# A change to a kernel

A Trainium2 kernel in Tile for eight cores. Each change is traced through the code before it is run; then its result is given, and at the end why.

## The inputs

From the reference program:

~~~python
kernel_name = 'mk_recurrent_d1_jaxref_r8_319757'
~~~

The reference program's inputs, by name, type and shape, before any split over the cores:

~~~text
L0_attn_x: bfloat16 [16, 256, 128]
L0_attn_W_re0: bfloat16 [128, 64]
L0_attn_b_re0: bfloat16 [64]
L0_attn_W_im0: bfloat16 [128, 64]
L0_attn_b_im0: bfloat16 [64]
L0_attn_W_re1: bfloat16 [128, 64]
L0_attn_b_re1: bfloat16 [64]
L0_attn_W_im1: bfloat16 [128, 64]
L0_attn_b_im1: bfloat16 [64]
L0_attn_W_gate: bfloat16 [128, 128]
L0_attn_b_gate: bfloat16 [128]
L0_ffn_Wg: bfloat16 [128, 8]
L0_ffn_bg: bfloat16 [8]
L0_ffn_W1: bfloat16 [8, 128, 512]
L0_ffn_W2: bfloat16 [8, 512, 128]
L0_ffn_W3: bfloat16 [8, 128, 512]
~~~

## The kernel

This version passes the check below.

~~~python
import ml_dtypes
import numpy as np
from concourse import bass, dve_ops, mybir
from concourse.libnrt import (
    PhysicalAddress,
    get_dma_mask_from_physical,
    logical_to_physical_core_id,
)
AF = mybir.ActivationFunctionType
OP = mybir.AluOpType
AX = mybir.AxisListType
BF = mybir.dt.bfloat16
F16 = mybir.dt.float16
F32 = mybir.dt.float32
I32 = mybir.dt.int32
U16 = mybir.dt.uint16
ET = mybir.EngineType
E, D, H = 8, 128, 512
CAP = 256
BIG = 3.38e38
RND16 = 1.5 * 2.0 ** 27
R_SC = (0.999, 0.9)
TH_SC = (0.01, 1.0)
PADC = 264
GRP = ((0, 2), (2, 4), (4, 6), (6, 8))
def input_shard_spec():
    return {"L0_attn_x": (("core_a", "core_b", "hbm"), None, None)}
def _scan_consts():
    p = np.arange(128)
    out = np.zeros((128, 4, 3, 128))
    for s in range(2):
        r, th = R_SC[s], TH_SC[s]
        for i, d in enumerate((-1, 0, 1)):
            k = 2 * (p[None, :] - p[:, None]) + d
            mag = np.where(k >= 0, 0.5 * (1 - r) * r ** np.maximum(k, 0), 0.0)
            out[:, 2 * s, i] = mag * np.cos(th * k)
            out[:, 2 * s + 1, i] = -mag * np.sin(th * k)
    tt = out.reshape(128, -1).astype(ml_dtypes.bfloat16)
    full = tt.astype(np.float64).reshape(128, 4, 3, 128)
    cum = np.stack([full[:, :, 1] + full[:, :, 0], full[:, :, 2] + full[:, :, 1]]).sum(1)
    return tt, cum.transpose(1, 0, 2).reshape(4, 256).astype(ml_dtypes.bfloat16)
def kernel(tc, ins, outs):
    nc = tc.nc
    out = outs[0]
    P = "L0_attn_"
    x = ins[P + "x"]
    tt_c, cum_c = _scan_consts()
    tt_d = nc.inline_tensor(tt_c, name="k_scan")
    cum_d = nc.inline_tensor(cum_c, name="k_cum")
    pe, act, dve, pool, sp = nc.tensor, nc.scalar, nc.vector, nc.gpsimd, nc.sync
    with (
        tc.sbuf_pool(name="sb", bufs=1) as sb,
        tc.sbuf_pool(name="wk", bufs=5) as wk,
        tc.psum_pool(name="psa", bufs=3) as psA,
        tc.psum_pool(name="psb", bufs=3) as psB,
        tc.psum_pool(name="psy", bufs=1) as psY,
        tc.psum_pool(name="psx", bufs=1) as psX,
    ):
        x_sb = sb.tile([128, 4, 128], BF, name="x_sb")
        recv = [sb.tile([128, 8, 256], BF, name=f"recv{h}") for h in range(2)]
        ctx = tc.manual_schedule(engines={ET.PE, ET.Activation, ET.DVE, ET.Pool})
        ctx.__enter__()
        zero = sb.tile([128, 512], BF, name="zero")
        dve.memset(zero[:], 0.0)
        dif_i = sb.tile([128, 128], I32, name="dif_i")
        pool.iota(dif_i[:], [[1, 128]], base=0, channel_multiplier=-1)
        tie = sb.tile([128, 4, E], I32, name="tie")
        pool.iota(tie[:], [[0, 4], [-1, E]], base=7, channel_multiplier=0)
        e2_i = sb.tile([128, 4, E], I32, name="e2_i")
        pool.iota(e2_i[:], [[0, 4], [2, E]], base=0, channel_multiplier=0)
        eb_i = sb.tile([128, 16], I32, name="eb_i")
        pool.iota(eb_i[:], [[0, 2], [256, E]], base=0, channel_multiplier=0)
        val_i = sb.tile([128, 8], I32, name="val_i")
        pool.iota(val_i[:], [[256, 2], [0, 2], [128, 2]], base=0, channel_multiplier=1)
        it_i = sb.tile([128, 128], I32, name="it_i")
        pool.iota(it_i[:], [[0, 8], [1, 16]], base=0, channel_multiplier=0)
        col_i = sb.tile([128, 128], I32, name="col_i")
        pool.iota(col_i[:], [[16, 128]], base=0, channel_multiplier=0)
        blk_i = sb.tile([128, 8], I32, name="blk_i")
        pool.iota(blk_i[:], [[-16, 8]], base=0, channel_multiplier=1)
        cntp = sb.tile([128, 2, 16], F32, name="cntp")
        pre1 = sb.tile([128, 2, 16], F32, name="pre1")
        pre2 = sb.tile([128, 2, 16], F32, name="pre2")
        for tl in (cntp, pre1, pre2):
            pool.memset(tl[:, :, 0:8], 0.0)
        eye = sb.tile([128, 128], BF, name="eye")
        dve.tensor_scalar(eye[:], dif_i[:], 0.0, None, OP.is_equal)
        cen = sb.tile([128, 128], BF, name="cen")
        dve.tensor_scalar(cen[:], dif_i[:], 0.0, 1.0 / 128, OP.is_equal, OP.subtract)
        low = sb.tile([128, 128], BF, name="low")
        dve.tensor_scalar(low[:], dif_i[:], 0.0, None, OP.is_gt)
        one = sb.tile([128, 128], BF, name="one")
        dve.memset(one[:], 1.0)
        eb = sb.tile([128, 4 * E], BF, name="eb")
        dve.tensor_copy(eb[:], e2_i[:].rearrange("p a b -> p (a b)"))
        m75 = sb.tile([128, 4 * E], BF, name="m75")
        dve.memset(m75[:], -7.5 / 128)
        eb75 = sb.tile([128, 16], F32, name="eb75")
        dve.tensor_scalar(eb75[:], eb_i[:], 7.5, None, OP.subtract)
        val = sb.tile([128, 8], F32, name="val")
        dve.tensor_copy(val[:], val_i[:])
        it16 = sb.tile([128, 128], F16, name="it16")
        dve.tensor_scalar(it16[:], it_i[:], 7.5, None, OP.subtract)
        col16 = sb.tile([128, 128], F16, name="col16")
        dve.tensor_copy(col16[:], col_i[:])
        blk_f = sb.tile([128, 8], I32, name="blk_f")
        dve.tensor_scalar(blk_f[:], blk_i[:], 4, None, OP.arith_shift_right)
        sel_i = sb.tile([128, 128], I32, name="sel_i")
        dve.tensor_scalar(sel_i[:], dif_i[:], 15, None, OP.bitwise_and)
        blk = sb.tile([128, 8], F32, name="blk")
        dve.tensor_scalar(blk[:], blk_f[:], 0.0, None, OP.is_equal)
        sel = sb.tile([128, 128], F16, name="sel")
        dve.tensor_scalar(sel[:], sel_i[:], 0.0, None, OP.is_equal)
        eye, cen, low, one = eye[:], cen[:], low[:], one[:]
        it16, col16 = it16[:], col16[:]
        with tc.collective(
            replica_groups=[list(range(8))], shared_outs=[r[:] for r in recv], sems=2
        ) as cc:
            sp.dma_start(
                out=x_sb[:].rearrange("p (b c) d -> p b (c d)", c=2),
                in_=x.rearrange("b (p c) d -> p b (c d)", c=2),
            )
            act.preload_act_table_set("sqrt_and_others")
            wg = sb.tile([128, E], BF, name="wg")
            act.dma_start(out=wg[:], in_=ins["L0_ffn_Wg"][:, :])
            bg = sb.tile([128, E], BF, name="bg")
            act.dma_start(out=bg[:], in_=ins["L0_ffn_bg"][:].partition_broadcast(128))
            wb = sb.tile([128, 4, 64], BF, name="wb")
            bb = sb.tile([128, 2, 64], BF, name="bb")
            pool.memset(bb[:], 0.0)
            cum = sb.tile([128, 2, 128], BF, name="cum")
            pool.memset(cum[:], 0.0)
            names = ("re0", "im0", "re1", "im1")
            for i, nm in enumerate(names):
                pool.dma_start(out=wb[:, i, :], in_=ins[P + "W_" + nm][:, :])
            w1 = sb.tile([128, E, H], BF, name="w1")
            w3 = sb.tile([128, E, H], BF, name="w3")
            w2 = sb.tile([128, E, 4, D], BF, name="w2")
            W1, W3 = (ins["L0_ffn_" + k].rearrange("e d h -> d e h") for k in ("W1", "W3"))
            W2 = ins["L0_ffn_W2"].rearrange("e (p j) d -> p e j d", j=4)
            tt = sb.tile([128, 4, 384], BF, name="tt")
            wgate = sb.tile([128, 128], BF, name="wgate")
            bgate = sb.tile([128, 128], BF, name="bgate")
            pool.memset(bgate[:], 0.0)
            def load_w(lo, hi):
                sl = slice(lo, hi)
                sp.dma_start(out=w1[:, sl], in_=W1[:, sl])
                sp.dma_start(out=w3[:, sl], in_=W3[:, sl])
                sp.dma_start(out=w2[:, sl], in_=W2[:, sl])
            load_w(0, 1)
            load_w(1, 2)
            load_w(2, 4)
            for i, nm in enumerate(names):
                sp.dma_start(out=bb[i:i + 1, i // 2, :], in_=ins[P + "b_" + nm][:].unsqueeze(0))
            load_w(4, 6)
            sp.dma_start(out=tt[:].rearrange("p a b -> p (a b)"), in_=tt_d[:, :])
            sp.dma_start(out=cum[0:4].rearrange("p a b -> p (a b)"), in_=cum_d[:, :])
            load_w(6, 8)
            sp.dma_start(out=wgate[:], in_=ins[P + "W_gate"][:, :])
            sp.dma_start(out=bgate[0:1], in_=ins[P + "b_gate"][:].unsqueeze(0))
            rpe = [pe.shape_register(i) for i in range(16)]
            ract = [[act.shape_register(2 * (i % 8) + k) for k in range(2)] for i in range(16)]
            ryo = [[act.shape_register(16 + 2 * (i % 8) + k) for k in range(2)] for i in range(16)]
            rdve = [[dve.shape_register(2 * i + k) for k in range(2)] for i in range(16)]
            kpe = [pe.to_reg(1)]
            kact = [act.to_reg(v) for v in (1, 2, CAP, PADC, 0)]
            kdve = [dve.to_reg(v) for v in (1, 2, CAP, PADC)]
            why = "counts of at most 256 tokens and their prefix sums, by construction"
            def load(row, eng, mx, mn):
                return nc.values_load_multi_w_load_instructions(
                    row[0:1, :], engines=(eng,), min_val=mn, max_val=mx,
                    skip_runtime_bounds_check_because=why)[1]
            def shapes(eng, regs, k, cnt, lo_, hi_):
                for i in range(lo_, hi_, 2):
                    eng.move_shape(regs[i] + regs[i + 1],
                                   [[(k[0], cnt[j]), (s, k[1]), (k[0], k[0]), (k[0], k[0])]
                                    for j in (i, i + 1) for s in k[2:4]])
            def shapes_y(lo_, hi_):
                k = kact
                for i in range(lo_, hi_, 2):
                    act.move_shape(ryo[i] + ryo[i + 1],
                                   [[(k[0], nact[j]), (st_, k[1]), (k[0], k[0]), (k[0], k[0])]
                                    for j in (i, i + 1) for st_ in (k[4], oact[j])])
            eps = sb.tile([128, 1], F32, name="eps")
            dve.memset(eps[:], 1e-5)
            idx = [sb.tile([128, 4, 34], U16, name=f"idx{b}") for b in range(2)]
            idy = [sb.tile([128, 34], U16, name=f"idy{b}") for b in range(2)]
            yall = [sb.tile([128, 1024], BF, name=f"yall{b}") for b in range(2)]
            y_ps = psY.tile([128, 2, CAP], F32, name="y_ps")
            def warm(n_):
                for k in range(n_):
                    pe.matmul(y_ps[:].rearrange("p a b -> p (a b)"), zero[:, 0:128], zero[:])
            warm(4)
            for b in range(2):
                pool.memset(idx[b][:, :, 32:34], 0)
                pool.memset(idy[b][:, 32:34], 0)
            ps_xt = psB.tile([128, 512], BF, name="ps_xt", tag="B")
            for c in range(4):
                pe.transpose(ps_xt[:, c * 128:(c + 1) * 128], x_sb[:, c, :], eye)
            ps_wg = psB.tile([128, E], F32, name="ps_wg", tag="B")
            pe.matmul(ps_wg[:], cen, wg[:])
            xt = sb.tile([128, 512], BF, name="xt")
            warm(2)
            for i in range(2):
                act.copy(xt[:, i * 256:(i + 1) * 256], ps_xt[:, i * 256:(i + 1) * 256])
            st = sb.tile([128, 4, 6], F32, name="st")
            mv = sb.tile([128, 4, 2], F32, name="mv")
            wghl = sb.tile([128, 2, E], BF, name="wghl")
            for c in range(3):
                dve.bn_stats(st[:, c, :], x_sb[:, c, :])
            dve.tensor_copy(wghl[:, 0, :], ps_wg[:])
            dve.bn_stats(st[:, 3, :], x_sb[:, 3, :])
            dve.tensor_tensor(wghl[:, 1, :], ps_wg[:], wghl[:, 0, :], OP.subtract)
            for c in range(4):
                dve.bn_aggr(mv[:, c, :], st[:, c, :])
            ps_l = psX.tile([128, 4, E], F32, name="ps_l", tag="X")
            for c in range(4):
                for k in range(2):
                    pe.matmul(ps_l[:, c, :], xt[:, c * 128:(c + 1) * 128], wghl[:, k, :],
                              start=(k == 0), stop=(k == 1))
            sd = sb.tile([128, 4, 1], F32, name="sd")
            act.activation(sd[:], mv[:, :, 1:2], AF.Sqrt, bias=eps[:])
            act.preload_act_table_set("silu_and_others")
            rstd = sb.tile([128, 4, 1], F32, name="rstd")
            dve.reciprocal(rstd[:], sd[:])
            nmr = sb.tile([128, 2], F32, name="nmr")
            xn = sb.tile([128, 4, 128], BF, name="xn")
            for c in range(2):
                pool.tensor_scalar(xn[:, c, :], x_sb[:, c, :], mv[:, c, 0:1], rstd[:, c, :],
                                   OP.subtract, OP.mult)
            l0 = sb.tile([128, 4, E], F32, name="l0")
            dve.tensor_tensor(l0[:], ps_l[:], rstd[:].to_broadcast([128, 4, E]), OP.mult)
            dve.scalar_tensor_tensor(nmr[:], mv[:, 2:4, 0], -1.0, rstd[:, 2:4, 0], OP.mult, OP.mult)
            for c in range(2, 4):
                act.activation(xn[:, c, :], x_sb[:, c, :], AF.Identity, bias=nmr[:, c - 2:c - 1],
                               scale=rstd[:, c, :])
            l1 = sb.tile([128, 4, E], F32, name="l1")
            dve.tensor_tensor(l1[:], l0[:], bg[:].unsqueeze(1).to_broadcast([128, 4, E]), OP.add)
            lg = sb.tile([128, 4, E], F32, name="lg")
            dve.scalar_tensor_tensor(lg[:].bitcast(I32), l1[:].bitcast(I32), -8, tie[:],
                                     OP.bitwise_and, OP.bitwise_or)
            m8 = sb.tile([128, 4, 8], F32, name="m8")
            for c in range(4):
                dve.max(m8[:, c, :], lg[:, c, :])
            mk = sb.tile([128, 4, E], BF, name="mk")
            dve.tensor_tensor(mk[:], lg[:], m8[:, :, 1:2].to_broadcast([128, 4, E]), OP.is_ge)
            ps_r = psB.tile([128, 4, E], F32, name="ps_r", tag="B")
            warm(5)
            pe.matmul(ps_r[:].rearrange("p c e -> p (c e)"), one, eb[:], start=True, stop=False)
            pe.matmul(ps_r[:].rearrange("p c e -> p (c e)"), one, m75[:], start=False, stop=False)
            pe.matmul(ps_r[:].rearrange("p c e -> p (c e)"), low,
                      mk[:].rearrange("p c e -> p (c e)"), start=False, stop=False)
            mk4 = mk[:].rearrange("p (b c) e -> p b c e", c=2)
            pe.matmul(ps_r[:].rearrange("p (b c) e -> p b c e", c=2)[:, :, 1, :], one,
                      mk4[:, :, 0, :], start=False, stop=True)
            ps_c = psX.tile([128, 2, E], F32, name="ps_c", tag="X")
            for c in range(2):
                pe.matmul(ps_c[:], one, mk4[:, :, c, :], start=(c == 0), stop=(c == 1))
            warm(1)
            dm = sb.tile([128, 4], F32, name="dm")
            dve.tensor_tensor(dm[:], m8[:, :, 0], m8[:, :, 1], OP.subtract)
            th = sb.tile([128, 4], F32, name="th")
            act.activation(th[:], dm[:], AF.Tanh, scale=0.5)
            oh = sb.tile([128, 2, 4, E], BF, name="oh")
            dve.tensor_tensor(
                oh[:], lg[:].unsqueeze(1).to_broadcast([128, 2, 4, E]),
                m8[:, :, 0:2].rearrange("p q k -> p k q").unsqueeze(3).to_broadcast([128, 2, 4, E]),
                OP.is_equal)
            pr = sb.tile([128, 2, 4, E], F32, name="pr")
            dve.tensor_tensor(pr[:], oh[:], ps_r[:].unsqueeze(1).to_broadcast([128, 2, 4, E]), OP.mult)
            act.copy(cntp[:, :, 8:16], ps_c[:])
            nrow = sb.tile([1, 16], U16, name="nrow")
            dve.tensor_scalar(nrow[:].rearrange("p (b e) -> p b e", b=2), ps_c[0:1], 1.0, None, OP.max)
            pos = sb.tile([128, 8], F32, name="pos")
            dve.tensor_reduce(pos[:], pr[:].rearrange("p k q e -> p (k q) e"), AX.X, OP.add)
            wt = sb.tile([128, 2, 4], F32, name="wt")
            dve.tensor_scalar(wt[:, 0, :], th[:], 0.5, 0.5, OP.mult, OP.add)
            hi = sb.tile([128, 8], F32, name="hi")
            dve.tensor_scalar(hi[:], pos[:], RND16, RND16, OP.add, OP.subtract)
            dve.tensor_scalar(wt[:, 1, :], th[:], -0.5, 0.5, OP.mult, OP.add)
            lo = sb.tile([128, 8], F32, name="lo")
            dve.tensor_tensor(lo[:], pos[:], hi[:], OP.subtract)
            av = sb.tile([128, 8, 128], F16, name="av")
            ob = sb.tile([128, 8, 128], F16, name="ob")
            obc = sb.tile([128, 2, 2, 32], F16, name="obc")
            xw = sb.tile([128, 2, 4, 128], BF, name="xw")
            xwt = [sb.tile([128, 512], BF, name=f"xwt{b}") for b in range(2)]
            xs = [[sb.tile([128, 516], BF, name=f"xs{b}{g}") for g in range(4)] for b in range(2)]
            def weigh(b, eng, c, k):
                q = 2 * b + c
                if eng is act:
                    act.activation(xw[:, k, q, :], xn[:, q, :], AF.Copy, scale=wt[:, k, q:q + 1])
                else:
                    eng.tensor_scalar(xw[:, k, q, :], xn[:, q, :], wt[:, k, q:q + 1], None, OP.mult)
            def weigh_t(b, pool_=psX, tag="X"):
                ps = pool_.tile([128, 2, 2, 128], BF, name="ps_xw", tag=tag)
                for c in range(2):
                    for k in range(2):
                        pe.transpose(ps[:, k, c, :], xw[:, k, 2 * b + c, :], eye)
                return ps
            KC = ((0, 0), (0, 1), (1, 0), (1, 1))
            def kq(b, k, c):
                return k * 4 + 2 * b + c
            def put(b, lo_, hi_, ps):
                dve.tensor_copy(idx[b][:, lo_:hi_, 0:32], ps[:].rearrange("p (g w) -> p g w", w=32))
            def index_a(b, sel_=KC):
                for k, c in sel_:
                    q = kq(b, k, c)
                    dve.tensor_scalar(av[:, q, :], it16, lo[:, q:q + 1], None, OP.is_equal)
            def index_b(b, lo_, hi_, sel_=KC):
                cs_ = slice(lo_ * 32, hi_ * 32)
                for k, c in sel_:
                    q = kq(b, k, c)
                    dve.tensor_scalar(ob[:, q, cs_], col16[:, cs_], hi[:, q:q + 1], val[:, q:q + 1],
                                      OP.is_equal, OP.mult)
            def index_m(b, lo_, hi_, pool_=psX, tag="X"):
                ps = pool_.tile([128, (hi_ - lo_) * 32], F32, name="ps_i", tag=tag)
                cs_ = slice(lo_ * 32, hi_ * 32)
                for n_, (k, c) in enumerate(KC):
                    q = kq(b, k, c)
                    pe.matmul(ps[:], av[:, q, :], ob[:, q, cs_], start=(n_ == 0), stop=(n_ == 3))
                return ps
            def gather(b, lo_, hi_):
                for g in range(lo_, hi_):
                    pool.indirect_copy(xs[b][g][:], xwt[b][:], idx[b][:, g, 0:33], True)
            obq = obc[:].rearrange("p k c w -> p (k c) w")
            q0 = lambda t: t[:].rearrange("p (k b c) -> p k b c", k=2, b=2)[:, :, 0, :]
            dve.tensor_tensor(obc[:], col16[:, 0:32].unsqueeze(1).unsqueeze(1).to_broadcast([128, 2, 2, 32]),
                              q0(hi).unsqueeze(3).to_broadcast([128, 2, 2, 32]), OP.is_equal)
            weigh(0, pool, 0, 1)
            weigh(0, act, 0, 0)
            weigh(0, act, 1, 0)
            weigh(0, act, 1, 1)
            weigh(1, pool, 0, 0)
            weigh(1, pool, 0, 1)
            index_a(0)
            dve.tensor_tensor(obc[:], obc[:], q0(val).unsqueeze(3).to_broadcast([128, 2, 2, 32]), OP.mult)
            ndve = load(nrow, ET.DVE, CAP, 1)
            shapes(dve, rdve, kdve, ndve, 0, 4)
            ps_xn = psB.tile([128, 512], BF, name="ps_xn", tag="B")
            for c in range(4):
                pe.transpose(ps_xn[:, c * 128:(c + 1) * 128], xn[:, c, :], eye)
            xnt = sb.tile([128, 512], BF, name="xnt")
            warm(1)
            ps_xw0 = weigh_t(0, psA, "A")
            act.copy(xnt[:], ps_xn[:])
            xv = lambda b, k: xwt[b][:].rearrange("p (k c) -> p k c", k=2)[:, k, :]
            act.copy(xv(0, 0), ps_xw0[:, 0].rearrange("p c w -> p (c w)"))
            ps_i0 = psA.tile([128, 32], F32, name="ps_i", tag="A")
            for n_, (k, c) in enumerate(KC):
                pe.matmul(ps_i0[:], av[:, kq(0, k, c), :], obq[:, n_, :], start=(n_ == 0), stop=(n_ == 3))
            put(0, 0, 1, ps_i0)
            dve.tensor_copy(xv(0, 1), ps_xw0[:, 1].rearrange("p c w -> p (c w)"))
            gather(0, 0, 1)
            weigh(1, act, 1, 0)
            weigh(1, act, 1, 1)
            npe = load(nrow, ET.PE, CAP, 1)
            for i in range(0, 16, 4):
                pe.move_shape(rpe[i:i + 4], [[(kpe[0], npe[j])] + [(kpe[0], kpe[0])] * 3 for j in range(i, i + 4)])
            nact = load(nrow, ET.Activation, CAP, 1)
            shapes(act, ract, kact, nact, 0, 4)
            index_b(0, 1, 4)
            bt = sb.tile([128, 4, 256], BF, name="bt")
            ps_bt = {}
            def bt_mm(i, cc_):
                if cc_ == 0:
                    ps_bt[i] = psX.tile([128, 2, 256], F32, name="ps_b", tag="X")
                c = 2 * i + cc_
                pe.matmul(ps_bt[i][:, cc_, :], xnt[:, c * 128:(c + 1) * 128],
                          wb[:].rearrange("p a b -> p (a b)"))
            def bt_cp(i):
                act.copy(bt[:, 2 * i:2 * i + 2], ps_bt[i][:])
            h2 = sb.tile([128, 2, 256], BF, name="h2")
            ps_h = {}
            htok = sb.tile([128, 512], BF, name="htok")
            def conv(c_out, s):
                if c_out == 0 and s == 0:
                    ps_h[0] = psX.tile([128, 2, 2, 128], F32, name="ps_h", tag="X")
                if s == 0:
                    for b in range(2):
                        pe.matmul(ps_h[0][:, b, c_out, :], cum[:, c_out, :], bb[:].rearrange("p s w -> p (s w)"),
                                  start=(c_out + b == 0), stop=False)
                btv = bt[:].rearrange("p (b c) w -> p b c w", c=2)
                n_ = 0
                for ri in range(2):
                    k = 2 * s + ri
                    for c in range(2):
                        blk_ = 1 - c + c_out
                        pe.matmul(ps_h[0][:, :, c_out, s * 64:(s + 1) * 64],
                                  tt[:, k, blk_ * 128:(blk_ + 1) * 128],
                                  btv[:, :, c, k * 64:(k + 1) * 64],
                                  start=False, stop=(c_out + s + n_ == 5))
                        n_ += 1
            def conv2():
                act.copy(htok[:], ps_h[0][:].rearrange("p b c d -> p (b c d)"))
            def h_t():
                ps_h[1] = psX.tile([128, 512], BF, name="ps_t", tag="X")
                for q in range(4):
                    pe.transpose(ps_h[1][:, q * 128:(q + 1) * 128], htok[:, q * 128:(q + 1) * 128], eye)
            def h_cp():
                dve.tensor_copy(h2[:].rearrange("p b w -> p (b w)"), ps_h[1][:])
            hbg = sb.tile([128, 128], BF, name="hbg")
            tg = sb.tile([128, 2, 256], BF, name="tg")
            s_g = sb.tile([128, 2, 2, 128], BF, name="s_g")
            ps_g = {}
            def gate(b):
                if b == 0:
                    ps_g[0] = psX.tile([128, 4, 128], F32, name="ps_g", tag="X")
                for q in (2 * b, 2 * b + 1):
                    pe.matmul(ps_g[0][:, q, :], h2[:, q // 2, (q % 2) * 128:(q % 2 + 1) * 128], wgate[:],
                              start=True, stop=False)
                    pe.matmul(ps_g[0][:, q, :], one, hbg[:], start=False, stop=True)
            def gate_a():
                act.activation(tg[:].rearrange("p b w -> p (b w)"), ps_g[0][:].rearrange("p q d -> p (q d)"), AF.Tanh)
            ps_s = {}
            def gate_s(b):
                sv, hv = s_g[:, b].rearrange("p c d -> p (c d)"), htok[:, b * 256:(b + 1) * 256]
                if b == 1:
                    dve.scalar_tensor_tensor(sv, tg[:, b, :], 1.0, hv, OP.add, OP.mult)
                else:
                    pool.tensor_tensor(sv, tg[:, b, :], hv, OP.mult)
                    pool.tensor_tensor(sv, sv, hv, OP.add)
            dif = sb.tile([128, 2, 2, E], F32, name="dif")
            dsel = sb.tile([128, 2, 4, E], F32, name="dsel")
            dps = sb.tile([128, 8], F32, name="dps")
            cps = sb.tile([128, 8], F32, name="cps")
            cbk = sb.tile([128, 8, 8], F16, name="cbk")
            def compact(step):
                if step == -1:
                    dve.tensor_scalar(hbg[:], bgate[:], 0.5, None, OP.mult)
                elif step == 0:
                    be = lambda t: t.rearrange("p (b o e) -> p b o e", b=2, o=1).to_broadcast([128, 2, 2, E])
                    pool.tensor_tensor(dif[:], be(off[:].rearrange("p b e -> p (b e)")), be(eb75[:]), OP.subtract)
                elif step == 1:
                    pool.tensor_tensor(dsel[:], oh[:],
                                      dif[:].rearrange("p b c e -> p (b c) e").unsqueeze(1).to_broadcast([128, 2, 4, E]),
                                      OP.mult)
                elif step == 2:
                    d3 = dsel[:].rearrange("p k q e -> p (k q) e")
                    for w_ in (4, 2):
                        pool.tensor_tensor(d3[:, :, 0:w_], d3[:, :, 0:w_], d3[:, :, w_:2 * w_], OP.add)
                    pool.tensor_tensor(dps[:].unsqueeze(2), d3[:, :, 0:1], d3[:, :, 1:2], OP.add)
                elif step == 3:
                    pool.tensor_tensor(cps[:], dps[:], pos[:], OP.add)
                elif step == 4:
                    pool.tensor_tensor(cbk[:], cps[:].unsqueeze(2).to_broadcast([128, 8, 8]),
                                      blk[:].unsqueeze(1).to_broadcast([128, 8, 8]), OP.mult)
                elif step == 5:
                    ps_j = ps_s["j"] = psB.tile([128, 2, 2, 16], F32, name="ps_j", tag="B")
                    pe.matmul(ps_j[:].rearrange("p k b c -> p (k b c)"), sel[:],
                              cbk[:].rearrange("p q w -> p (q w)"))
                else:
                    ps_j = ps_s["j"]
                    for b in range(2):
                        dve.tensor_copy(idy[b][:, 0:32].rearrange("p (k c) -> p k c", k=2), ps_j[:, :, b, :])
            off = sb.tile([128, 2, E], F32, name="off")
            orow = sb.tile([1, 16], U16, name="orow")
            def offsets():
                pool.tensor_tensor(pre1[:, :, 8:16], cntp[:, :, 8:16], cntp[:, :, 7:15], OP.add)
                pool.tensor_tensor(pre2[:, :, 8:16], pre1[:, :, 8:16], pre1[:, :, 6:14], OP.add)
                pool.tensor_tensor(off[:], pre2[:, :, 7:15], pre2[:, :, 3:11], OP.add)
            def offrow():
                pool.tensor_scalar(orow[:].rearrange("p (b e) -> p b e", b=2), off[0:1], float(CAP), None, OP.add)
            units = [(b, e) for b in range(2) for e in range(E)]
            hid = {}
            def up(i, jp):
                b, e = units[i]
                g = e // 2
                xe = xs[b][g][:, (e - GRP[g][0]) * CAP:(e - GRP[g][0] + 1) * CAP].shape_from_register(rpe[i])
                pa = psA.tile([128, 2, CAP], F32, name="pa", tag="A")
                pb = psB.tile([128, 2, CAP], F32, name="pb", tag="B")
                for w, pt in ((w1, pa), (w3, pb)):
                    we = w[:, e, :].rearrange("d (p j) -> d j p", j=4)
                    for jj in range(2):
                        pe.matmul(pt[:, jj, :].shape_from_register(rpe[i]), we[:, 2 * jp + jj, :], xe)
                sa = wk.tile([128, 2, PADC], BF, name="sa")
                act.activation(sa[:, :, 0:CAP].shape_from_register(ract[i][1]),
                               pa[:].shape_from_register(ract[i][0]), AF.Silu)
                hd = wk.tile([128, 2, PADC], BF, name="hd")
                dve.custom_op(dve_ops.TENSOR_MUL_SAT,
                              out=hd[:, :, 0:CAP].shape_from_register(rdve[i][1]),
                              in0=pb[:].shape_from_register(rdve[i][0]),
                              in1=sa[:, :, 0:CAP].shape_from_register(rdve[i][1]),
                              s0=BIG, s1=-BIG)
                hid[i, jp] = hd
            def down(i, jp):
                b, e = units[i]
                hd = hid.pop((i, jp))
                yp = ytile(i)
                for jj in range(2):
                    j = 2 * jp + jj
                    pe.matmul(yp.shape_from_register(rpe[i]), w2[:, e, j, :],
                              hd[:, jj, 0:CAP].shape_from_register(rpe[i]),
                              start=(j == 0), stop=(j == 3))
            last = {}
            def ytile(i):
                if i < 14:
                    return y_ps[:, i % 2, :]
                if i not in last:
                    pl, tg_ = ((psX, "X"), (psB, "B"))[i - 14]
                    last[i] = pl.tile([128, 512], F32, name="y_last", tag=tg_)
                return last[i][:, 0:CAP]
            def evac(i):
                src = y_ps[:, i % 2, :] if i < 14 else last[i][:, 0:CAP]
                act.activation(yall[units[i][0]][:].shape_from_register(ryo[i][1]),
                               src.unsqueeze(1).to_broadcast([128, 4, CAP]).shape_from_register(ryo[i][0]),
                               AF.Copy)
            ygs, accs, sgs = {}, {}, {}
            def fin_gather(h):
                yg = ygs[h] = sb.tile([128, 516], BF, name=f"yg{h}")
                pool.indirect_copy(yg[:], yall[h][:, CAP:CAP + 512], idy[h][:, 0:33], True)
            def fin_acc(h):
                yg = ygs[h]
                acc = accs[h] = psB.tile([128, 2, 128], F32, name="acc", tag="B")
                pe.matmul(acc[:], eye, xn[:, 2 * h:2 * h + 2, :], start=True, stop=False)
                for c in range(2):
                    for k in range(2):
                        o = k * 256 + c * 128
                        pe.matmul(acc[:, c, :], yg[:, o:o + 128], eye, start=False, stop=(c + k == 2))
            def fin_silu(h):
                g = sgs[h] = wk.tile([128, 2, 128], BF, name="g")
                act.activation(g[:], accs[h][:], AF.Silu)
            def fin_send(h):
                g = sgs[h]
                sg = wk.tile([128, 2, 128], BF, name="sg")
                eng = dve if h else pool
                eng.tensor_tensor(sg[:], g[:], s_g[:, h], OP.mult)
                mine = sb.tile([128, 256], BF, name=f"mine{h}")
                eng.tensor_tensor(mine[:].rearrange("p (c d) -> p c d", c=2), sg[:],
                                  x_sb[:, 2 * h:2 * h + 2, :], OP.add)
                rows = out[:, :, :].rearrange("(r h) (p c) d -> h p r (c d)", h=2, c=2)[h]
                for arm in tc.SwitchCoreId([ET.Pool, ET.SP], n=256):
                    me = arm.logical % 8
                    base = arm.logical - me
                    ph = int(arm) % 128
                    if me == 0:
                        tot = 0
                        for r in range(1, 8):
                            src = logical_to_physical_core_id(base + r, arm.node_id_4, trn_type="TRN2")
                            tot += bin(get_dma_mask_from_physical(src, ph)).count("1")
                        cc.wait_entry_barrier(synchronizes=[recv[h][:]])
                        cc.wait_inc(cc.sems[h], tot, acquire=[recv[h][:]])
                        sp.dma_start(out=rows[:, 0, :], in_=mine[:])
                        sp.dma_start(out=rows[:, 1:, :], in_=recv[h][:, 1:, :])
                    else:
                        dst = logical_to_physical_core_id(base, arm.node_id_4, trn_type="TRN2")
                        pa = PhysicalAddress.from_phys(dst, node_id=arm.node_id_4)
                        cc.remote_dma(recv[h][:, me, :], mine[:], remote_sem=cc.sems[h],
                                      pid=pa.pnc, routing_id=pa.rid,
                                      dma_engine_mask=get_dma_mask_from_physical(ph, dst))
            tmp = {}
            def sh(eng, i):
                shapes(*((act, ract, kact, nact) if eng is act else (dve, rdve, kdve, ndve)), i, i + 4)
            def xw1_t():
                tmp["xw1"] = weigh_t(1, psB, "B")
            def xw1_cp():
                act.copy(xwt[1][:], tmp["xw1"][:].rearrange("p k c w -> p (k c w)"))
            def idx_m():
                tmp["i1"] = index_m(1, 0, 4)
            def idx_put():
                put(1, 0, 4, tmp["i1"])
                gather(1, 0, 1)
                for st_ in range(3, 5):
                    compact(st_)
                gather(1, 1, 4)
            pre = {
                1: lambda: xw1_cp(),
                3: lambda: sh(dve, 4),
                4: lambda: sh(act, 4),
                5: lambda: bt_cp(1),
                6: lambda: shapes_y(4, 8),
                9: lambda: sh(dve, 8),
                10: lambda: (idx_put(), sh(act, 8)),
                13: lambda: shapes_y(8, 10),
                14: lambda: sh(dve, 12),
                16: lambda: conv2(),
                17: lambda: shapes_y(10, 12),
                18: lambda: (compact(6), sh(act, 12)),
                20: lambda: (h_cp(), shapes_y(12, 14)),
                21: lambda: compact(-1),
                24: lambda: shapes_y(14, 16),
                25: lambda: (gate_a(), gate_s(0)),
                26: lambda: (fin_silu(0), gate_s(1)),
                27: lambda: fin_send(0),
            }
            post = {
                0: lambda: index_a(1, KC[2:3]),
                1: lambda: (index_a(1, KC[3:]), bt_mm(1, 0)),
                2: lambda: (index_b(1, 0, 4, KC[:1]), bt_mm(1, 1)),
                3: lambda: index_b(1, 0, 4, KC[1:2]),
                4: lambda: index_b(1, 0, 4, KC[2:3]),
                5: lambda: index_b(1, 0, 4, KC[3:]),
                8: lambda: idx_m(),
                11: lambda: conv(0, 0),
                12: lambda: conv(0, 1),
                13: lambda: conv(1, 0),
                14: lambda: conv(1, 1),
                16: lambda: compact(5),
                18: lambda: h_t(),
                20: lambda: fin_gather(0),
                22: lambda: gate(0),
                23: lambda: gate(1),
                24: lambda: fin_acc(0),
            }
            bt_mm(0, 0)
            bt_mm(0, 1)
            bt_cp(0)
            xw1_t()
            tmp["i0"] = index_m(0, 1, 4, psA, "A")
            index_a(1, KC[:2])
            put(0, 1, 4, tmp["i0"])
            offsets()
            gather(0, 1, 2)
            offrow()
            gather(0, 2, 4)
            for st_ in range(3):
                compact(st_)
            halves = [(i, jp) for i in range(len(units)) for jp in range(2)]
            nh = len(halves)
            for t in range(nh):
                i, jp = halves[t]
                pre.get(t, lambda: None)()
                up(i, jp)
                post.get(t, lambda: None)()
                if t == 3:
                    oact = load(orow, ET.Activation, 768, 256)
                    shapes_y(0, 4)
                if t >= 5 and t % 4 in (1, 2):
                    base_ = t - 5 if t % 4 == 1 else t - 4
                    down(*halves[base_])
                    down(*halves[base_ + 1])
                if t >= 7 and t % 4 == 3:
                    evac((t - 7) // 2)
                    evac((t - 7) // 2 + 1)
            for h in range(nh - 4, nh):
                down(*halves[h])
            evac(14)
            evac(15)
            fin_gather(1)
            fin_acc(1)
            fin_silu(1)
            fin_send(1)
            ctx.__exit__(None, None, None)
~~~

## The check

Each version is built for the chip and then run in the instruction-level simulator with its race detector on. The run must end, and the outputs must be finite and agree with the reference within bounds. A version can fail by a data race, a semaphore race, a deadlock, NaN or inf, wrong values, a read of memory that it has not written, or a refusal by the build. The simulator fills memory that was never written with NaN and refuses most reads of bytes that still belong to an earlier tile. Tile gives a tile its slot at its first write; tiles of one tag take their slots in the order in which the code first writes them, while other ready work may be reordered; a deadlock over slots is found when the kernel is built.

## Change 1, to the kernel above

~~~diff
--- before.py
+++ after.py
@@ -368,8 +368,8 @@
                 c = 2 * i + cc_
                 pe.matmul(ps_bt[i][:, cc_, :], xnt[:, c * 128:(c + 1) * 128],
                           wb[:].rearrange("p a b -> p (a b)"))
-            def bt_cp(i):
-                act.copy(bt[:, 2 * i:2 * i + 2], ps_bt[i][:])
+            def bt_cp(i, c0=0, c1=2):
+                act.copy(bt[:, 2 * i + c0:2 * i + c1], ps_bt[i][:, c0:c1])
             h2 = sb.tile([128, 2, 256], BF, name="h2")
             ps_h = {}
             htok = sb.tile([128, 512], BF, name="htok")
@@ -392,9 +392,11 @@
                                   start=False, stop=(c_out + s + n_ == 5))
                         n_ += 1
             def conv2():
-                act.copy(htok[:], ps_h[0][:].rearrange("p b c d -> p (b c d)"))
+                act.copy(htok[:, 0:256], ps_h[0][:, 0].rearrange("p c d -> p (c d)"))
+                dve.tensor_copy(htok[:, 256:512], ps_h[0][:, 1].rearrange("p c d -> p (c d)"))
             def h_t():
-                ps_h[1] = psX.tile([128, 512], BF, name="ps_t", tag="X")
+                ps_h[2] = psX.tile([128, 512], F32, name="ps_t", tag="X")
+                ps_h[1] = ps_h[2][:, 0:256].bitcast(BF)
                 for q in range(4):
                     pe.transpose(ps_h[1][:, q * 128:(q + 1) * 128], htok[:, q * 128:(q + 1) * 128], eye)
             def h_cp():
@@ -410,8 +412,8 @@
                     pe.matmul(ps_g[0][:, q, :], h2[:, q // 2, (q % 2) * 128:(q % 2 + 1) * 128], wgate[:],
                               start=True, stop=False)
                     pe.matmul(ps_g[0][:, q, :], one, hbg[:], start=False, stop=True)
-            def gate_a():
-                act.activation(tg[:].rearrange("p b w -> p (b w)"), ps_g[0][:].rearrange("p q d -> p (q d)"), AF.Tanh)
+            def gate_a(b):
+                act.activation(tg[:, b, :], ps_g[0][:, 2 * b:2 * b + 2].rearrange("p q d -> p (q d)"), AF.Tanh)
             ps_s = {}
             def gate_s(b):
                 sv, hv = s_g[:, b].rearrange("p c d -> p (c d)"), htok[:, b * 256:(b + 1) * 256]
@@ -446,8 +448,8 @@
                     pool.tensor_tensor(cbk[:], cps[:].unsqueeze(2).to_broadcast([128, 8, 8]),
                                       blk[:].unsqueeze(1).to_broadcast([128, 8, 8]), OP.mult)
                 elif step == 5:
-                    ps_j = ps_s["j"] = psB.tile([128, 2, 2, 16], F32, name="ps_j", tag="B")
-                    pe.matmul(ps_j[:].rearrange("p k b c -> p (k b c)"), sel[:],
+                    ps_j = ps_s["j"] = ps_h[2][:, 256:320].rearrange("p (k b c) -> p k b c", k=2, b=2)
+                    pe.matmul(ps_h[2][:, 256:320], sel[:],
                               cbk[:].rearrange("p q w -> p (q w)"))
                 else:
                     ps_j = ps_s["j"]
@@ -553,8 +555,8 @@
                 shapes(*((act, ract, kact, nact) if eng is act else (dve, rdve, kdve, ndve)), i, i + 4)
             def xw1_t():
                 tmp["xw1"] = weigh_t(1, psB, "B")
-            def xw1_cp():
-                act.copy(xwt[1][:], tmp["xw1"][:].rearrange("p k c w -> p (k c w)"))
+            def xw1_cp(k):
+                act.copy(xwt[1][:, k * 256:(k + 1) * 256], tmp["xw1"][:, k].rearrange("p c w -> p (c w)"))
             def idx_m():
                 tmp["i1"] = index_m(1, 0, 4)
             def idx_put():
@@ -564,24 +566,27 @@
                     compact(st_)
                 gather(1, 1, 4)
             pre = {
-                1: lambda: xw1_cp(),
+                1: lambda: xw1_cp(0),
+                2: lambda: xw1_cp(1),
                 3: lambda: sh(dve, 4),
                 4: lambda: sh(act, 4),
-                5: lambda: bt_cp(1),
-                6: lambda: shapes_y(4, 8),
+                5: lambda: bt_cp(1, 0, 1),
+                6: lambda: (bt_cp(1, 1, 2), shapes_y(4, 8)),
                 9: lambda: sh(dve, 8),
                 10: lambda: (idx_put(), sh(act, 8)),
                 13: lambda: shapes_y(8, 10),
                 14: lambda: sh(dve, 12),
                 16: lambda: conv2(),
                 17: lambda: shapes_y(10, 12),
-                18: lambda: (compact(6), sh(act, 12)),
-                20: lambda: (h_cp(), shapes_y(12, 14)),
+                18: lambda: sh(act, 12),
+                20: lambda: (compact(6), h_cp(), shapes_y(12, 14)),
                 21: lambda: compact(-1),
-                24: lambda: shapes_y(14, 16),
-                25: lambda: (gate_a(), gate_s(0)),
-                26: lambda: (fin_silu(0), gate_s(1)),
-                27: lambda: fin_send(0),
+                21: lambda: compact(-1),
+                24: lambda: gate_a(0),
+                25: lambda: (gate_a(1), gate_s(0)),
+                26: lambda: fin_silu(0),
+                27: lambda: (fin_send(0), shapes_y(14, 16)),
+                28: lambda: gate_s(1),
             }
             post = {
                 0: lambda: index_a(1, KC[2:3]),
@@ -595,11 +600,10 @@
                 12: lambda: conv(0, 1),
                 13: lambda: conv(1, 0),
                 14: lambda: conv(1, 1),
-                16: lambda: compact(5),
-                18: lambda: h_t(),
+                18: lambda: (h_t(), compact(5)),
                 20: lambda: fin_gather(0),
-                22: lambda: gate(0),
-                23: lambda: gate(1),
+                21: lambda: gate(0),
+                22: lambda: gate(1),
                 24: lambda: fin_acc(0),
             }
             bt_mm(0, 0)
@@ -631,9 +635,13 @@
                     down(*halves[base_ + 1])
                 if t >= 7 and t % 4 == 3:
                     evac((t - 7) // 2)
-                    evac((t - 7) // 2 + 1)
-            for h in range(nh - 4, nh):
-                down(*halves[h])
+                if t >= 8 and t % 4 == 0:
+                    evac((t - 8) // 2 + 1)
+            down(*halves[nh - 4])
+            down(*halves[nh - 3])
+            evac(13)
+            down(*halves[nh - 2])
+            down(*halves[nh - 1])
             evac(14)
             evac(15)
             fin_gather(1)
~~~

### Trace

1. Hunks in order.
   - `bt_cp` gains a range and is split over t = 5 and 6 (psX tile `ps_b`).
   - `conv2` is split between ACT and DVE, both reading `ps_h[0]`.
   - `h_t` allocates an F32 X tile `ps_h[2]`; its first 256 words, bitcast to BF, become `ps_h[1]`.
   - `gate_a` takes b.
   - `compact(5)` writes words 256:320 of `ps_h[2]` in place of its own psB tile.
   - `xw1_cp` is split over t = 1 and 2.
   - `pre` and `post` entries move: compact(5) and compact(6) later, gates earlier, `gate_a`/`gate_s` respread, `shapes_y(14, 16)` to t = 27. Key 21 is repeated.
   - The odd `evac` moves from t%4==3 to the next t%4==0, and the tail is rewritten with `evac(13)` between the downs.

2. `bt_cp`: could the split leave part of `bt` unread or hold the X slot too long? With i=1 the writes are bt[:, 2:3] at t=5 and bt[:, 3:4] at t=6, from ps columns 0:1 and 1:2. The matmuls that fill them are in post 1 and post 2. The next X tile is `idx_m` in post 8, after both copies in code order. `conv` reads `bt` from post 11. Nothing is lost.

3. `xw1_cp`: psB has 3 slots. `xw1` holds one, and `pb` of t=0 and t=1 hold two. At t=2 `pb` needs one of these three slots free again, and `pre` 2 places `xw1_cp(1)` on ACT before up(2). ACT's work in the loop ahead of that copy is `xw1_cp(0)` and the Silu of t=0 and t=1, none of which needs up(2), so no cycle forms. `xwt[1]` is first gathered at t=10.

4. `conv2`: `ps_h[0]` is [128,2,2,128] F32, which is 2 KiB and so one bank. ACT reads half 0 and DVE half 1. The Trainium skill's PSUM page counts a read against a read from two engines in one bank and quadrant as a collision. Both reads are of one Tile tensor, and Tile serializes two engines on the same bank within a tensor, so the DVE copy is ordered against the ACT copy. Both halves of `htok` are written at t=16, before `h_t` in post 18.

5. `h_t` and `compact(5)` share a bank: does the later matmul spoil the transposes? The transposes fill words 0:256 (512 BF elements). `pe.matmul(ps_h[2][:, 256:320], sel[:],` writes 64 other words. Its start clears written-bits, not data, as the PSUM page states, and nothing accumulates there afterwards. `ps_j` is 64 = 2·2·16, which matches the rearrange. `cbk` is ready from `compact(4)` at t=10. Readers `compact(6)` and `h_cp` are both on DVE in `pre` 20; the next X tile, `ps_g`, comes in post 21. No slot cycle, and 2 KiB is one bank.

6. Gates: `hbg` is written by `compact(-1)` at pre 21, before gate(0) in post 21. The repeated key builds one entry. `gate_a(0)` at t=24 follows gate(1) in post 22. `gate_s(0)` is at 25, `fin_send(0)` at 27 reads `s_g[:, 0]`. `gate_s(1)` at 28 precedes `fin_send(1)`. The X tile for unit 14 follows both `gate_a` calls.

7. Registers: `ryo` has period 8. `shapes_y(8, 10)` at t=13 replaces units 0 and 1, whose evacs are at t=7 and t=8. `shapes_y(10, 12)` at 17 replaces 2 and 3, evacuated at 11 and 12. `shapes_y(12, 14)` at pre 20 replaces 4 and 5, evacuated at 15 and 16. `shapes_y(14, 16)` at 27 replaces 6 and 7, evacuated at 19 and 20. It also precedes evac(14). Each move follows the old use on ACT.

8. The evac loop by hand. Even: t=7 → evac(0); t=19 → evac(6); t=31 → evac(12). Odd: t=8 → (0)//2+1 = 1; t=20 → 12//2+1 = 7; t=28 → 11; evac(13) is after the loop. Every unit is evacuated once. Slot 1 of `y_ps`: unit 1 is finished at t=6 and evacuated at t=8, and unit 3 begins at t=10, so no overwrite. In the tail, unit 14 goes to its own X tile and evac(13) follows down of unit 13 at t=30.

9. Who reads `yall[0]`? Units 0..7 are b=0, so evac(7) is one of its writers. The reader is `20: lambda: fin_gather(0),` in `post`: `pool.indirect_copy(yg[:], yall[h][:, CAP:CAP + 512], idy[h][:, 0:33], True)`. Is evac(7) before it? Within t=20 the code runs `pre`, `up`, `post.get(t, ...)()`, and only then `if t >= 8 and t % 4 == 0: evac((t - 8) // 2 + 1)`. So the gather is traced before evac(7). Formerly evac(7) was at the end of t=19.

10. Does anything still order evac(7) ahead of the gather? Tile takes dependencies from the traced access history. At the gather, the history of `yall[0]` holds evac(0) to evac(6); evac(7), traced later, becomes a write after a read and must wait for the gather. The order is therefore fixed the wrong way, without a race. No cycle results either: the gather needs evac(6) and `idy[0]` from pre 20, both issued earlier.

11. What lies in the missing bytes? `evac` writes each unit's count at 0 and at `oact`, which is 256 plus the prefix sum. Batch 0 has 256 tokens with two experts each, so the eight counts fill 512 columns, 256 to 767. Expert 7's run is the last, ending at 767. Earlier units fill only up to its start. No memset of `yall` is printed, the pool has bufs=1, and the tile has its own name. So the tail of the 512 columns was never written in this run whenever expert 7 has tokens.

12. The path of those bytes: the gather indexes them for every token routed to expert 7, into `yg0`; `fin_acc(0)` multiplies `yg` by `eye`, adding into `acc`. The simulator fills unwritten memory with NaN, so the gather takes NaN into `yg0`, the matmul spreads it, and Silu and `mine0` carry it to the output. Finite stale data is not available there. The same event could be reported as an unwritten read.

13. Weighing: splits, bank sharing, registers and slots all close. The gather ahead of evac(7) is certain on every schedule, given tokens at expert 7 of batch 0. It should show as NaN on the way to the output; a label of never-written memory is the second choice.

Verdict before the run: it produces NaN or inf (chance of passing: 4 in 100).

### Result

The version read memory that it had not written, or went out of bounds.

~~~text
concourse.bass_interp.WorkerFailure: Worker process crashed during simulation: 1 (exit code 1), 2 (exit code 1), 3 (exit code 1), 4 (exit code 1), 5 (exit code 1), 6 (exit code 1), 7 (exit code 1), 8 (exit code 1)
Worker 1 raised RuntimeError: Attempt to read data for sbuf tensor yall0_241 (id: 51) accessed memory that's partially uninitialized
(The other workers' errors are in this exception's `raised`, and on stderr.)
~~~

## Trying a fix

Steps 9 to 11 found it: `yall0_241` in the message is `yall[0]`, the source of `fin_gather(0)` in `post` 20, traced before `evac(7)` at that turn's end. The gather must follow `evac(7)`; moving it to `post` 21 keeps the spread evacuations. `fin_gather(1)` already follows `evac(15)`.

~~~diff
--- before.py
+++ after.py
@@ -602,6 +602,5 @@
                 14: lambda: conv(1, 1),
                 18: lambda: (h_t(), compact(5)),
-                20: lambda: fin_gather(0),
-                21: lambda: gate(0),
+                21: lambda: (fin_gather(0), gate(0)),
                 22: lambda: gate(1),
                 24: lambda: fin_acc(0),
~~~

`evac(7)` closes t = 20, so a gather in `post` 21 finds all eight runs of batch 0 written, 512 columns in all. `fin_acc(0)` in `post` 24 still follows it, and `gate_s(0)` on Pool comes only at t = 25. No tile, slot or register move is added. The remaining risk is a second fault in the gates, the accumulation or the rewritten tail that the early crash hid; the slot and register counts there close. Chance of passing: 90 in 100.

The patched version passed the check.

The run confirms the move of the gather to `post` 21: the read is no longer refused, the outputs agree, and none of the second faults the forecast allowed for showed (the patched version was not run on a chip). The patch cures the order. It adds no wait beyond the needed one on evac(7) and moves only the gather, one turn later than the change had left it; the split copies, shared bank and moved evacuations stay, though no run tested one of them alone. The repeated key 21 in `pre` is harmless.

## Why change 1 failed

In straight code like this kernel's, the access history makes a read wait, of the writes, only for those traced before it; Tile builds the order from that history. A write traced later is held behind the read instead, so a wrong code order becomes a fixed wrong order without a race. Before the change, `evac((t - 7) // 2 + 1)` ran evac(7) at t=19, ahead of the `post` entry of t=20.

A chip would be harmed too: the gather would take whatever SBUF held for tokens of expert 7 (not run).

The trace in hindsight. The cause is right, but the predicted symptom is not. Steps 9 to 11 decided it.

Step 12 is false where it says "the gather takes NaN into `yg0`": the simulator refused the read, so no NaN passed on. Its last sentence allowed for that report. Step 13 is false: "It should show as NaN on the way to the output". The report was of uninitialized memory, which the trace put second.

Recounted: evac(7) at t=20, evac(6) at t=19, evac(13) after the loop; `ryo` reuse and slot turns agree, and the patched version, which keeps them, passed. The message settles that columns were missing; it fits tokens at expert 7 of batch 0, which step 11 left conditional. No step rested on left-out lines.

To carry over. When a change delays a writer to a later point of a loop body, compare its new place with every reader's place within the same trip. In straight code like this kernel's, the access history alone does not make a read traced before the write wait for it, and in this run the read of partly unwritten bytes was refused before any NaN could travel.
